# A change to a kernel

A Trainium2 kernel in raw Bass. Each change is traced through the code before it is run; then its result is given, and at the end why.

## The inputs

From the reference program:

~~~python
kernel_name = 'mk_metaformer_d4_conv_nhwc256_r2_9624d7'
~~~

The reference program's inputs, by name, type and shape:

~~~text
x: float32 [8, 32, 32, 128]
L0_conv_w1: float32 [128, 16]
L0_conv_b1: float32 [16]
L0_conv_w2: float32 [16, 128]
L0_conv_b2: float32 [128]
L0_conv_gamma: float32 [128]
L0_conv_beta: float32 [128]
L0_conv_moving_mean: float32 [128]
L0_conv_moving_var: float32 [128]
L0_ffn_gate_w: float32 [128, 8]
L0_ffn_gate_b: float32 [8]
L0_ffn_w1: float32 [8, 128, 512]
L0_ffn_b1: float32 [8, 512]
L0_ffn_w2: float32 [8, 512, 128]
L0_ffn_b2: float32 [8, 128]
L1_conv_W1: float32 [128, 32]
L1_conv_b1: float32 [32]
L1_conv_W2: float32 [32, 72]
L1_conv_b2: float32 [72]
L1_ffn_Wg: float32 [128, 8]
L1_ffn_bg: float32 [8]
L1_ffn_W1: float32 [8, 128, 512]
L1_ffn_b1: float32 [8, 512]
L1_ffn_W2: float32 [8, 512, 128]
L1_ffn_b2: float32 [8, 128]
L2_conv_base_weight: float32 [128, 128]
L2_conv_spline_weight: float32 [128, 128, 9]
L2_conv_spline_scaler: float32 [128, 128]
L2_conv_bn_base_gamma: float32 [128]
L2_conv_bn_base_beta: float32 [128]
L2_conv_bn_base_mean: float32 [128]
L2_conv_bn_base_var: float32 [128]
L2_conv_bn_spline_gamma: float32 [128]
L2_conv_bn_spline_beta: float32 [128]
L2_conv_bn_spline_mean: float32 [128]
L2_conv_bn_spline_var: float32 [128]
L2_ffn_gate_w: float32 [128, 8]
L2_ffn_gate_b: float32 [8]
L2_ffn_W1: float32 [8, 128, 256]
L2_ffn_b1: float32 [8, 256]
L2_ffn_W2: float32 [8, 256, 128]
L2_ffn_b2: float32 [8, 128]
L3_conv_W: float32 [128, 128]
L3_ffn_gate_w: float32 [128, 16]
L3_ffn_gate_b: float32 [16]
L3_ffn_w1: float32 [16, 128, 256]
L3_ffn_w2: float32 [16, 128, 256]
L3_ffn_w3: float32 [16, 256, 128]
~~~

## The kernel

This version passes the check below. Parts that the changes do not touch are left out, as marked.

~~~python
from contextlib import ExitStack
import numpy as np
import concourse.bass as bass
from concourse import mybir
ALU = mybir.AluOpType
ACT = mybir.ActivationFunctionType
AX = mybir.AxisListType
F32 = mybir.dt.float32
BF16 = mybir.dt.bfloat16
I32 = mybir.dt.int32
P = 128
C = 128
B, HH, WW = 8, 32, 32
IMG = HH * WW
N = B * IMG
NT = N // P
TPB = IMG // P
# ... lines 18 to 23 left out
FFN = [
    dict(E=8, F=512, K=1, over_chosen=False, act=ACT.Relu, gated=False, capacity=1280, guard=True),
# ... lines 26 to 32 left out
        self.base = 0
class Chain:
    def __init__(self, eng, sem, before):
        self.eng, self.sem, self.before, self.n = eng, sem, before, 0
    def note(self, ins):
        self.n += 1
        ins.then_inc(self.sem.h, 1)
    def settle(self):
        self.eng.wait_ge(self.sem.h, self.before + self.n)
    def link(self, ins):
        self.note(ins)
        self.settle()
# ... lines 45 to 66 left out
class Core:
    def __init__(self, nc, ctx, ins, out):
# ... lines 69 to 74 left out
        self.ch = sb("channel_major", [P, B * 34 * 34])
        self.rows0 = sb("rows_first_choice", [P, NT, ROW])
        self.rows1 = sb("rows_second_choice", [P, NT, ROW])
        self.wts = sb("expert_weights", [P, 12288])
        self.ps = ctx.enter_context(nc.psum_tensor("psum", [P, 8, BANK], F32))
# ... lines 80 to 93 left out
        self.eps3, self.eps5, self.eps6, self.eps7 = (self.eps[:, j:j + 1] for j in range(4))
# ... lines 95 to 164 left out
def finish_stats(dve, k, ch, tiles=slice(0, NT)):
# ... lines 166 to 169 left out
    ch.note(dve.tensor_tensor(var4, col(1), col(4), ALU.subtract))
# ... lines 171 to 174 left out
    ch.link(dve.scalar_tensor_tensor(out=var4, in0=spare, scalar=4.0 / C, in1=var4, op0=ALU.mult, op1=ALU.add))
def norm_mixer(k, layer):
# ... lines 177 to 185 left out
    def when(name, n):
        return s[name].h, s[name].base + n
    with ExitStack() as ctx, nc.Block() as block:
# ... lines 189 to 206 left out
        def _(dve):
            if layer == 0:
                dve.memset(k.ch[:], 0.0).then_inc(s["border_cleared"].h, 1)
            for b in range(B):
                ch = Chain(dve, s["norm_step"], s["norm_step"].base + b * per)
# ... lines 212 to 220 left out
            ch = Chain(dve, s["norm_step"], s["norm_step"].base + B * per)
# ... lines 222 to 224 left out
            dve.reciprocal(k.rstd[:], k.rstd[:]).then_inc(s["rstd_ready"].h, 1)
# ... lines 226 to 228 left out
            for b in range(B):
                for t in (b * TPB + j for j in range(TPB) if j % 4 != 3):
                    ins = dve.tensor_scalar(k.xn[:, t, :], k.x[:, t, :], k.mean[:, t:t + 1], k.rstd[:, t:t + 1],
                                            ALU.subtract, ALU.mult)
# ... lines 233 to 245 left out
        def _(act):
            act.wait_ge(*when("norm_step", B * per + STAT_OPS))
            act.activation(k.rstd[:], k.var4[:], ACT.Sqrt, bias=k.eps6, scale=0.25).then_inc(s["root_ready"].h, 1)
# ... lines 249 to 251 left out
            def normalise(b):
                for t in range(b * TPB + 3, (b + 1) * TPB, 4):
                    ins = act.activation(k.xn[:, t, :], k.x[:, t, :], ACT.Identity, scale=k.rstd[:, t:t + 1],
                                         bias=k.var4[:, t:t + 1])
                ins.then_inc(s["norm_rest"].h, 1)
            def keep(b):
# ... lines 258 to 261 left out
                else:
                    ins = act.activation(k.ch[:, b * IMG:(b + 1) * IMG], turned.rearrange("p a n -> p (a n)"), ACT.Copy)
# ... lines 264 to 289 left out
class Router:
    BANK_A, BANK_B = 6, 7
    def __init__(self, k, layer, ctx, mixed, mixed_ready, room=None, scalar_norm=False, halves=None, folded=None):
# ... lines 293 to 324 left out
        self.turned = sb("turned_rows", [P, IMG])
# ... lines 326 to 354 left out
    def when(self, name, n):
        return self.s[name].h, self.s[name].base + n
# ... lines 357 to 419 left out
    def reset(self, dve):
        k, E, lo = self.k, self.E, self.first_tiles
        ch = Chain(dve, self.s["route_reset"], self.s["route_reset"].base)
# ... lines 423 to 437 left out
    def add_half(self, dve, b, h):
        k = self.k
        ch = Chain(dve, self.s["add_step"], self.s["add_step"].base + b * self.stat_ops + h * (1 + TPB // 2))
# ... lines 441 to 447 left out
    def add(self, dve, b):
# ... lines 449 to 454 left out
        ch = Chain(dve, self.s["add_step"], self.s["add_step"].base + b * self.stat_ops)
# ... lines 456 to 467 left out
    def norm(self, dve, b):
        k, tiles = self.k, slice(b * TPB, (b + 1) * TPB)
        dve.wait_ge(*self.when("route_root", b + 1))
        dve.reciprocal(k.rstd[:, tiles], k.rstd[:, tiles]).then_inc(self.s["route_rstd"].h, 1)
        dve.wait_ge(*self.when("route_rstd", b + 1))
        for t in range(b * TPB, (b + 1) * TPB):
            ins = dve.tensor_scalar(k.rows0[:, t, 0:C], k.x[:, t, :], k.mean[:, t:t + 1], k.rstd[:, t:t + 1],
                                    ALU.subtract, ALU.mult)
        ins.then_inc(self.s["rows_ready"].h, 1)
        self.address(dve, b)
    def invert(self, dve, b):
        k, tiles = self.k, slice(b * TPB, (b + 1) * TPB)
        dve.wait_ge(*self.when("route_root", b + 1))
        dve.reciprocal(k.rstd[:, tiles], k.rstd[:, tiles]).then_inc(self.s["route_rstd"].h, 1)
# ... lines 482 to 490 left out
    def choose(self, dve, b):
        k, E, K = self.k, self.E, self.K
        lg, lg2, oh, top, ex, msk = self.lg, self.lg2, self.oh, self.top, self.ex, self.msk
        ch = Chain(dve, self.s["choose_step"], self.s["choose_step"].base + b * self.choose_ops)
# ... lines 495 to 507 left out
        if K == 2:
# ... lines 509 to 512 left out
            ch.note(dve.tensor_tensor(ex[:, :, E], top[:, 2, :], top[:, 0, :], ALU.subtract))
        else:
            dve.tensor_copy(msk[:, 0:TPB, :], oh[0][:]).then_inc(self.s["chosen"].h, 1)
        ch.note(dve.tensor_tensor(ex[:, :, 0:E], lg[:], self.over_e(top[:, 0, :]), ALU.subtract))
        assert ch.n == self.choose_ops, ch.n
    def place(self, dve, b):
# ... lines 519 to 521 left out
        ch = Chain(dve, self.s["place_step"], self.s["place_step"].base + b * self.place_ops)
# ... lines 523 to 539 left out
        ch.link(dve.reciprocal(w0, wsum[:, 0, :]))
# ... lines 541 to 555 left out
        ch.note(dve.scalar_tensor_tensor(out=self.seg_tmp[:, 0, 0:n], in0=here, scalar=mine, in1=self.seg_step[:, 0:n],
                                         op0=ALU.is_le, op1=ALU.mult, accum_out=tile))
        ch.link(dve.scalar_tensor_tensor(out=self.seg_tmp[:, 1, 0:n], in0=here, scalar=mine, in1=jumps,
                                         op0=ALU.is_le, op1=ALU.mult, accum_out=row))
# ... lines 560 to 562 left out
    def plan_first(self, dve):
        k, E = self.k, self.E
        whole = self.seg_len[:, 0:E]
        ch = Chain(dve, self.s["plan_step"], self.s["plan_step"].base)
# ... lines 567 to 574 left out
    def plan_second(self, dve):
        k, E, n = self.k, self.E, 2 * self.E
        whole, start, jump = self.seg_len[:, 0:E], self.seg_start, self.seg_jump
        ch = Chain(dve, self.s["plan_step"], self.s["plan_step"].base + self.plan_ops)
# ... lines 579 to 586 left out
        ch.note(dve.tensor_tensor(self.seg_len[:, E:n], self.ntf[:], whole, ALU.subtract))
        ch.link(dve.scalar_tensor_tensor(out=start[:, E:n], in0=whole, scalar=float(P), in1=start[:, 0:E], op0=ALU.mult,
                                         op1=ALU.add))
        ch.note(dve.tensor_tensor_scan(self.seg_end[:], self.seg_ones[:], self.seg_len[:], 0.0, ALU.mult, ALU.add))
        ch.link(dve.tensor_tensor(jump[:], start[:, 1:n + 1], start[:, 0:n], ALU.subtract))
        ch.link(dve.scalar_tensor_tensor(out=jump[:], in0=self.seg_len[:], scalar=float(-P), in1=jump[:], op0=ALU.mult,
                                         op1=ALU.add))
# ... lines 594 to 601 left out
    def root(self, act, b):
        k, tiles = self.k, slice(b * TPB, (b + 1) * TPB)
        act.wait_ge(*self.when("add_step", (b + 1) * self.stat_ops))
        act.activation(k.rstd[:, tiles], k.var4[:, tiles], ACT.Sqrt, bias=k.eps5,
                       scale=0.25).then_inc(self.s["route_root"].h, 1)
    def normalise(self, act, b):
        k = self.k
        act.wait_ge(*self.when("route_rstd", 2 * b + 2))
        for t in range(b * TPB, (b + 1) * TPB):
            ins = act.activation(k.rows0[:, t, 0:C], k.x[:, t, :], ACT.Identity, scale=k.rstd[:, t:t + 1],
                                 bias=k.var4[:, t:t + 1])
# ... lines 613 to 666 left out
def expert_weight_loads(k, layer):
    f = FFN[layer]
    E, F = f["E"], f["F"]
    _, _, w1, b1, w2, b2 = ffn_inputs(k, layer)
# ... lines 671 to 675 left out
    return [(first[:, :, 0:F], w1.rearrange("e c f -> c e f")),
            (first[:, :, F:2 * F], b1.rearrange("e c f -> c e f")),
# ... lines 678 to 692 left out
class Experts:
    PSX, PSH, PSY = 0, 2, 4
    HB = 4
    def __init__(self, k, layer, ctx, route):
# ... lines 697 to 703 left out
        self.b1, self.b2 = (None, None) if f["gated"] else (ffn_inputs(k, layer)[3], ffn_inputs(k, layer)[5])
# ... lines 705 to 726 left out
        if self.b2 is not None:
            self.b2rows, self.wb = room(0, E, C), room(0, 4, C)
            self.bcol = ctx.enter_context(nc.sbuf_tensor(f"bias_columns_{layer}", [P, E * J], F32))
    def when(self, name, n):
        return self.s[name].h, self.s[name].base + n
# ... lines 732 to 752 left out
    def sync_early(self, sp):
        if self.b1 is not None:
            sp.dma_start(self.bcol[:], self.b1.rearrange("e (j h) -> h (e j)", h=P),
# ... lines 756 to 837 left out
    def scalar(self, act):
# ... lines 839 to 845 left out
        def activate(t, u):
# ... lines 847 to 857 left out
            for j in range(self.J):
                cols = slice(j * P, (j + 1) * P)
                ins = act.activation(self.hs[:, u % self.HB, cols], k.ps[:, self.PSH + u % 2, cols], f["act"],
                                     bias=self.bcol[:, bass.ds(e * self.J + j, 1)])
# ... lines 862 to 889 left out
    def vector(self, dve):
# ... lines 891 to 919 left out
        def guard(t, u):
            clamped, odd, nan = (self.gm[:, 2 * j:2 * j + 2, :] for j in range(3))
            y, zeros = self.ys[:, u:u + 2, :], k.zeros[:].unsqueeze(1).to_broadcast([P, 2, C])
            ch = Chain(dve, self.s["guard_step"], self.s["guard_step"].base + t * 3)
            dve.wait_ge(*self.when("y_read", t + 2))
            ch.note(dve.tensor_scalar(clamped, y, 1e4, -1e4, ALU.min, ALU.max))
            ch.note(dve.scalar_tensor_tensor(out=odd, in0=y, scalar=0.0, in1=zeros, op0=ALU.mult, op1=ALU.not_equal))
            ch.note(dve.tensor_tensor(nan, y, y, ALU.not_equal))
            ch.settle()
            ch.note(dve.tensor_copy(self.carry[:, 0:1], k.zeros[:, 0:1]))
            ch.link(dve.copy_predicated(y, odd.bitcast(I32), clamped))
            ch.note(dve.tensor_copy(self.carry[:, 1:2], k.zeros[:, 0:1]))
            dve.copy_predicated(y, nan.bitcast(I32), zeros).then_inc(self.s["y_guarded"].h, 2)
            assert ch.n == 6
        add, norm, choose, place, plan = self.tail["dve"]
        def step(t, u, last):
            at = t if isinstance(t, int) else -1
            if not last and self.vector_copies:
                copy_weights(t + 1, (u + 1) % RING)
            if not last:
                copy_rows(t + 1, (u + 1) % RING)
            if at == add:
                route.add(dve, B - 1)
            if at == norm:
                (route.invert if route.scalar_norm else route.norm)(dve, B - 1)
            if at == choose:
                route.choose(dve, B - 1)
            if at == place:
                route.place(dve, B - 1)
            if at == plan:
                route.plan_second(dve)
            if self.gated:
                gate(t, u)
            if past(t, 2):
                scale(t - 2, (u - 2) % RING)
                if self.guard and u % 2:
                    guard(t - 3, (u - 3) % RING)
        dve.wait_ge(*route.when("table_loaded", 32))
        dve.wait_ge(self.s_row[0].h, self.s_row[0].base + 16)
        if self.vector_copies:
            self.weights_here(dve)
            copy_weights(0, 0)
        copy_rows(0, 0)
        self.tiles(dve, step)
        for t in (self.T - 2, self.T - 1):
            scale(t, t % RING)
        if self.guard:
            guard(self.T - 2, (self.T - 2) % RING)
    def gpsimd(self, pool):
        k, route, T = self.k, self.route, self.T
        last = pool.to_reg(N * self.K - 1)
        start = self.tail["send"]
        for t in range(T):
            u = t % RING
            if t == start:
                route.slots_known(pool, B - 1)
            if 0 <= t - start < TPB:
                route.send_tile(pool, B - 1, t - start)
            pool.wait_ge(*self.when("y_guarded" if self.guard else "y_read", t + 1))
            pool.indirect_dma_start(
                out=k.returned[0:N * self.K, :],
                out_offset=bass.IndirectOffsetOnAxis(ap=self.rt[:, u, C:C + 1].bitcast(I32), axis=0),
                in_=self.ys[:, u, :], in_offset=None, bounds_check=last, oob_is_err=False).then_inc(self.s_out[u].h, 16)
        for u in range(RING):
            pool.wait_ge(self.s_out[u].h, self.s_out[u].base + 16 * self.uses[u])
    def done(self):
        k, T = self.k, self.T
        k.advance(x_turned=T, x_copied=T, w_copied=0 if self.vector_copies else T, hidden_ready=T, act_ready=T,
                  y_ready=T, y_read=T, weights_loaded=self.loads)
        if self.gated:
            k.advance(gated_ready=T)
        if self.guard:
            k.advance(guard_step=3 * T, y_guarded=T)
        if self.b2 is not None:
            k.advance(bias_columns=16, bias_rows=16, bias_weighted=T)
        for r in range(RING):
            self.s_row[r].base += 16 * self.uses[r]
            self.s_out[r].base += 16 * self.uses[r]
def load_columns(sp, sem, dst, vectors):
    for j, v in enumerate(vectors):
        sp.dma_start(dst[:, j:j + 1], v.rearrange("(c a) -> c a", a=1)).then_inc(sem.h, 16)
def mixer_fractal(k):
# ... lines 1002 to 1008 stand in the diff
    slope_scale = 0.1 / LN2
    norm_scale = slope_scale * float(np.sqrt(5.0) * LN2)
    ch4 = k.ch[:].rearrange("p (b h w) -> p b h w", b=B, h=34)
    inner = ch4[:, :, 1:33, 1:33]
    slope = k.flat(k.rows0).rearrange("p (b n) -> p b n", b=B)[:, :, 0:IMG]
    energy = k.mixed.rearrange("p (b n) -> p b n", b=B)
    with ExitStack() as ctx, nc.Block() as block:
        def sb(name, shape, dt=F32):
            return ctx.enter_context(nc.sbuf_tensor(name, shape, dt))
        w = k.wts[:]
        taken = 0
        def grid(rows, cols):
            nonlocal taken
            at, taken = taken, taken + rows * cols
            return w[:, at:at + rows * cols].rearrange("p (h w) -> p h w", w=cols)
        wide2, s2, wide4, s4, wide8, s8 = (grid(r, c) for r, c in ((34, 33), (33, 37), (37, 35), (35, 43), (43, 39),
                                                                   (40, 40)))
        assert taken <= 9216
        log_store = sb("logs", [P, 4 * IMG + 8 * WW])
        logs = log_store[:, 0:4 * IMG].rearrange("p (a n) -> p a n", a=4)
        wide16 = log_store[:, 3 * IMG:].rearrange("p (h w) -> p h w", w=WW)
        s16 = wide16[:, 0:HH, :]
        minus = sb("minus_identity", [P, P])
        contrast = [k.ps[:, 2 * j:2 * j + 2, :].rearrange("p a n -> p (a n)") for j in range(3)]
        sqr = [w[:, 10240:11264], w[:, 11264:12288], w[:, 9216:10240]]
        vec = sb("mix_vectors", [P, 8])
        w1 = sb("squeeze_w", [P, RED])
        w2 = sb("excite_w", [RED, P])
        b1 = sb("squeeze_b", [RED, 1])
        rng = sb("range", [P, 2, B])
        rngall = sb("range_all", [P, 2, B])
        inv = sb("range_inverse", [P, B])
        lowest = sb("lowest", [P, B])
        sums = sb("slope_sums", [P, B])
        sq = sb("squeezed", [P, B])
        hid = sb("squeeze_hidden", [RED, B])
        exc = sb("excite", [P, B])
        bn = sb("bn_scale", [P, 4])
        def fold(pe, b):
            for t in range(TPB):
                pe.matmul(k.ps[:, 6 + t // 4, (t % 4) * P:(t % 4 + 1) * P], k.ident[:], k.x[:, b * TPB + t, :],
                          start=(t % 4 == 0), stop=False, skip_group_check=True)
            pe.wait_ge(*when("mix_excited", b + 1))
            for t in range(TPB):
                pe.matmul(k.ps[:, 6 + t // 4, (t % 4) * P:(t % 4 + 1) * P], logs[:, 2 + b % 2, t * P:(t + 1) * P],
                          k.ident[:], start=False, stop=False, skip_group_check=True)
            pe.wait_ge(*when("mix_used", b + 1))
            for t in range(TPB):
                ins = pe.matmul(k.ps[:, 6 + t // 4, (t % 4) * P:(t % 4 + 1) * P], energy[:, b, t * P:(t + 1) * P], minus[:],
                                start=False, stop=True, skip_group_check=True)
            return ins
        route = Router(k, 0, ctx, None, None, room=w[:, 8192:10024], scalar_norm=True, folded=fold)
        ex = Experts(k, 0, ctx, route)
        @block.sync
        def _(sp):
            load_columns(sp, s["mix_loaded"], vec, [i["L0_conv_b2"], i["L0_conv_gamma"], i["L0_conv_beta"],
                                                    i["L0_conv_moving_mean"], i["L0_conv_moving_var"]])
            sp.dma_start(w1[:], i["L0_conv_w1"]).then_inc(s["mix_loaded"].h, 16)
            sp.dma_start(w2[:], i["L0_conv_w2"]).then_inc(s["mix_loaded"].h, 16)
            sp.dma_start(b1[:], i["L0_conv_b1"].rearrange("(c a) -> c a", a=1)).then_inc(s["mix_loaded"].h, 16)
            sp.wait_ge(*when("mix_loaded", 16 * 8))
            sp.wait_ge(*when("mix_logs", 4 * B))
            ex.sync_early(sp)
            route.load_gate(sp)
            route.load_weights(sp)
            ex.sync(sp)
        BOX = 9
        PRE = 6
        def picture(v):
            return v.rearrange("p (h w) -> p h w", w=WW)
        @block.vector
        def _(dve):
            ch = Chain(dve, s["mix_v"], s["mix_v"].base)
            dve.tensor_scalar(minus[:], k.ident[:], -1.0, None, ALU.mult).then_inc(s["mix_minus"].h, 1)
# ... lines 1083 to 1088 stand in the diff
            ch.link(dve.reciprocal(inv[:], inv[:]))
            ch.link(dve.tensor_scalar(lowest[:], rngall[:, 1, :], -1.0, None, ALU.mult))
            assert ch.n == PRE
            def make_slope(b):
                dve.wait_ge(*when("mix_squares", 5 * b + 3))
                dve.scalar_tensor_tensor(out=slope[:, b, :], in0=contrast[0], scalar=3.0, in1=slope[:, b, :], op0=ALU.mult,
                                         op1=ALU.add, accum_out=sums[:, b:b + 1]).then_inc(s["mix_sim"].h, 1)
            def make_energy(b):
                c2 = Chain(dve, s["mix_energy"], s["mix_energy"].base + b * 3)
                dve.wait_ge(*when("mix_squares", 5 * b + 4))
                c2.link(dve.tensor_tensor(sqr[0], sqr[0], sqr[1], ALU.add))
                c2.link(dve.tensor_tensor(sqr[0], sqr[0], sqr[2], ALU.add))
                dve.wait_ge(*when("mix_squares", 5 * (b + 1)))
                c2.link(dve.tensor_tensor(energy[:, b, :], sqr[0], energy[:, b, :], ALU.mult))
            for b in range(B):
                ch = Chain(dve, s["mix_v"], s["mix_v"].base + PRE + b * BOX)
                if b == 0:
                    dve.wait_ge(*when("mix_zeroed", 1))
                ch.link(dve.tensor_scalar(inner[:, b], inner[:, b], lowest[:, b:b + 1], inv[:, b:b + 1],
                                          ALU.subtract, ALU.mult))
                def across(out, src, shift):
                    cols = out.shape[2]
                    ch.link(dve.tensor_tensor(out, src[:, :, 0:cols], src[:, :, shift:shift + cols], ALU.add))
                def down(out, src, shift):
                    rows = out.shape[1]
                    ch.link(dve.tensor_tensor(out, src[:, 0:rows, :], src[:, shift:shift + rows, :], ALU.add))
                across(wide2[:, 1:33, :], ch4[:, b, 1:33, :], 1)
                if b:
                    dve.wait_ge(*when("mix_logs", 4 * b - 3))
                down(s2[:, :, 2:35], wide2, 1)
                across(wide4[:, 2:35, :], s2, 2)
                if b:
                    dve.wait_ge(*when("mix_logs", 4 * b - 2))
                down(s4[:, :, 4:39], wide4, 2)
                if b:
                    make_slope(b - 1)
                across(wide8[:, 4:39, :], s4, 4)
                if b:
                    dve.wait_ge(*when("mix_logs", 4 * b - 1))
                down(s8[:, 0:39, 0:39], wide8, 4)
                if b:
                    dve.wait_ge(*when("mix_contrast", 3 * b))
                across(wide16, s8, 8)
                down(s16, wide16, 8)
                assert ch.n == BOX
# ... lines 1134 to 1166 stand in the diff
                assert c2.n == BLEND
                dve.tensor_tensor(at, logs[:, 0, :], logs[:, 1, :], ALU.mult).then_inc(s["mix_used"].h, 1)
                if b:
                    route.place(dve, b - 1)
            ex.vector(dve)
        @block.gpsimd
        def _(pool):
            pool.wait_ge(*when("mix_range", 1))
            pool.partition_all_reduce(rngall[:].rearrange("p a b -> p (a b)"), rng[:].rearrange("p a b -> p (a b)"), P,
                                      bass.bass_isa.ReduceOp.max).then_inc(s["mix_allmax"].h, 1)
            route.send_most(pool)
            ex.gpsimd(pool)
# ... lines 1179 to 1184 stand in the diff
                if b and j == 0:
                    act.wait_ge(*when("mix_contrast", 3 * b))
# ... lines 1187 to 1195 stand in the diff
                        act.activation(slope[:, b, :], contrast[1], ACT.Copy).then_inc(s["mix_squares"].h, 1)
            def square_slope(b):
                act.wait_ge(*when("mix_sim", b + 1))
                act.activation(energy[:, b, :], slope[:, b, :], ACT.Square, scale=norm_scale).then_inc(s["mix_squares"].h, 1)
            for b in range(B):
                if b:
                    squares(b - 1)
                for j in range(3):
                    log(b, j)
                if b:
                    square_slope(b - 1)
# ... lines 1207 to 1224 stand in the diff
                               bias=bn[:, 2:3]).then_inc(s["mix_sig"].h, 1)
                act.wait_ge(*when("mix_sig", 2 * b + 1))
                act.activation(slope[:, b, :], slope[:, b, :], ACT.Square, scale=norm_scale).then_inc(s["mix_sig"].h, 1)
                if b >= 2:
# ... lines 1229 to 1234 stand in the diff
                    route.keep_sum(act, b - 1)
                    route.root(act, b - 1)
# ... lines 1237 to 1242 stand in the diff
            ex.scalar(act)
        @block.tensor
        def _(pe):
            pe.wait_ge(*when("mix_minus", 1))
            plus = k.ident[:]
            terms = {1: ((plus, 2), (minus[:], 1)), 0: ((plus, 3), (minus[:], 0)),
                     2: ((plus, 3), (plus, 0), (minus[:], 2), (minus[:], 1))}
            for b in range(B):
                pe.wait_ge(*when("mix_logs", 4 * b + 3))
                if b:
                    pe.wait_ge(*when("mix_squares", 5 * b))
                    pe.wait_ge(*when("mix_sim", b))
                for n, (j, parts) in enumerate(terms.items()):
                    if n == 1:
                        pe.wait_ge(*when("mix_logs", 4 * b + 4))
                    for half in range(2):
                        for m, (weights, scale) in enumerate(parts):
                            ins = pe.matmul(k.ps[:, 2 * j + half, :], weights,
                                            logs[:, scale, half * BANK:(half + 1) * BANK],
                                            start=(m == 0), stop=(m == len(parts) - 1))
                    ins.then_inc(s["mix_contrast"].h, 1)
            pe.wait_ge(*when("mix_loaded", 16 * 8))
            pe.wait_ge(*when("mix_prep", 1))
            pe.wait_ge(*when("mix_squares", 5 * B))
            pe.matmul(k.ps[0:RED, 0, 0:B], w1[:], sq[:], start=True, stop=True).then_inc(s["mix_mm"].h, 1)
            pe.wait_ge(*when("mix_excite", 1))
            pe.matmul(k.ps[:, 1, 0:B], w2[:], hid[:], start=True, stop=True).then_inc(s["mix_mm"].h, 1)
            for b in range(B - 1):
                route.turn_back(pe, b)
                route.turn_rows(pe, b)
                route.gate(pe, b)
                route.rank(pe, b)
            ex.tensor(pe)
    ex.done()
    route.done()
def mixer_involution(k):
    nc, i = k.nc, k.ins
    RED = i["L1_conv_W1"].shape[1]
    TAPS = 9
    GROUPS = i["L1_conv_W2"].shape[1] // TAPS
    GC = C // GROUPS
    PER = 2 * TAPS
    names = ("inv_loaded", "inv_prep", "inv_bias", "inv_ones", "inv_hidden", "inv_part", "inv_rest", "inv_kernel", "inv_product",
             "inv_sum", "inv_stored")
    s = {n: k.sem(n) for n in names}
    loads = 16 * (4 * 2 + 2)
    PREP = 1 + 5 + 8 + 3 + 1
    def when(name, n):
        return s[name].h, s[name].base + n
    ch4 = k.ch[:].rearrange("p (b h w) -> p b h w", b=B, h=34)
    with ExitStack() as ctx, nc.Block() as block:
        def sb(name, shape, dt=F32):
            return ctx.enter_context(nc.sbuf_tensor(name, shape, dt))
        tail = slice(7 * TPB * ROW, 7 * TPB * ROW + 2 * BANK)
        hidden_parts = k.flat(k.rows0)[:, tail].bitcast(BF16).rearrange("p (x a n) -> p x a n", x=2, a=2)
        hid_a, hid_b = hidden_parts[:, 0], hidden_parts[:, 1]
        rest = sb("hidden_rest", [P, BANK])
        prods = [k.flat(k.rows1)[:, tail][:, 0:BANK], k.flat(k.rows1)[:, tail][:, BANK:2 * BANK]]
        used = 2 * FFN[1]["E"] * FFN[1]["F"]
        spans = k.wts[:, used:used + TAPS * C].bitcast(BF16).rearrange("p (x n) -> p x n", x=2)
        span_a, span_b = spans[:, 0], spans[:, 1]
        gather = k.wts[:, used + TAPS * C:used + 2 * TAPS * C].rearrange("p (t c) -> p t c", t=TAPS)
        left = used + 2 * TAPS * C
        mixed_first = k.wts[:, left:left + IMG]
        prods.append(k.wts[:, left + IMG:left + IMG + BANK])
        prods.append(sb("last_product", [P, BANK])[:])
        bias_row = k.flat(k.rows1)[0:1, 0:TAPS * C]
        def mixed(b):
            return mixed_first if b == 0 else k.ch[:, (b - 1) * 34 * 34:(b - 1) * 34 * 34 + IMG]
        route = Router(k, 1, ctx, mixed, lambda b: (s["inv_stored"], s["inv_stored"].base + 2 * (b + 1)))
        ex = Experts(k, 1, ctx, route)
        w1 = sb("reduce_w", [P, RED])
        w1r = sb("reduce_w_four_times", [P, 4, RED])
        w2 = sb("span_w", [P, GROUPS * TAPS])
        w2p = sb("span_w_parts", [P, 5, GROUPS * TAPS], BF16)
        b2row = sb("span_b_row", [1, GROUPS * TAPS])
        b1 = sb("reduce_b", [P, 1])
        b2 = sb("span_b", [P, TAPS])
        @block.sync
        def _(sp):
            for g in range(4):
                rows = slice(RED * g, RED * (g + 1))
                sp.dma_start(w2[rows, :], i["L1_conv_W2"]).then_inc(s["inv_loaded"].h, 16)
                sp.dma_start(b1[rows, :], i["L1_conv_b1"].rearrange("(c a) -> c a", a=1)).then_inc(s["inv_loaded"].h, 16)
# ... lines 1327 to 1393 left out
        def _(act):
            act.wait_ge(*when("inv_loaded", loads))
            def bias(b, half):
# ... lines 1397 to 1400 left out
                act.activation(hid_a[:, half, :], k.ps[:, 0, :], ACT.Identity, bias=b1[:]).then_inc(s["inv_part"].h, 1)
                act.wait_ge(*when("inv_part", 5 * h + 1))
                act.activation(hid_b[0:RED, half, :], hid_a[0:RED, half, :], ACT.Copy).then_inc(s["inv_part"].h, 1)
                act.wait_ge(*when("inv_rest", 3 * h + 1))
                act.activation(hid_b[RED:2 * RED, half, :], rest[RED:2 * RED, :], ACT.Copy).then_inc(s["inv_part"].h, 1)
                act.activation(hid_a[2 * RED:P, half, :], rest[2 * RED:P, :], ACT.Copy).then_inc(s["inv_part"].h, 1)
                act.activation(hid_b[2 * RED:3 * RED, half, :], rest[2 * RED:3 * RED, :], ACT.Copy).then_inc(s["inv_part"].h, 1)
# ... lines 1408 to 1411 left out
            bias(0, 0)
            for b in range(B):
                if b:
                    route.root(act, b - 1)
                bias(b, 1)
# ... lines 1417 to 1421 left out
                if b + 1 < B:
                    bias(b + 1, 0)
# ... lines 1424 to 1426 left out
        def _(dve):
            dve.wait_ge(*when("inv_loaded", loads))
            dve.tensor_copy(w1r[:], w1[:].unsqueeze(1).to_broadcast([P, 4, RED])).then_inc(s["inv_prep"].h, 1)
            ch = Chain(dve, s["inv_prep"], s["inv_prep"].base + 1)
            ch.link(dve.tensor_copy(w2p[:, 0, :], w2[:]))
            ch.link(dve.tensor_tensor(w2[:], w2[:], w2p[:, 0, :], ALU.subtract))
            ch.link(dve.tensor_copy(w2p[:, 1, :], w2[:]))
            ch.link(dve.tensor_tensor(w2[:], w2[:], w2p[:, 1, :], ALU.subtract))
            ch.link(dve.tensor_copy(w2p[:, 2, :], w2[:]))
            for x, parts in ((3, (0, 1, 0, 1)), (4, (2, 0, 2, 1))):
                for g, part in enumerate(parts):
                    rows = slice(RED * g, RED * (g + 1))
# ... lines 1439 to 1449 left out
            def leave(b, half):
# ... lines 1451 to 1454 left out
                dve.scalar_tensor_tensor(out=rest[:], in0=k.ps[:, 0, :], scalar=b1[:], in1=hid_a[:, half, :], op0=ALU.add,
                                         op1=ALU.subtract).then_inc(s["inv_rest"].h, 1)
            def third(b, half):
                dve.wait_ge(*when("inv_part", 5 * (2 * b + half) + 5))
                g1, g3 = slice(RED, 2 * RED), slice(3 * RED, P)
                dve.tensor_tensor(hid_b[g1, half, :], rest[g1, :], hid_b[g1, half, :], ALU.subtract).then_inc(s["inv_rest"].h, 1)
                dve.tensor_tensor(hid_b[g3, half, :], rest[g3, :], hid_a[g3, half, :], ALU.subtract).then_inc(s["inv_rest"].h, 1)
# ... lines 1462 to 1482 left out
def mixer_spline(k):
# ... lines 1484 to 1491 left out
    def when(name, n):
        return s[name].h, s[name].base + n
    with ExitStack() as ctx, nc.Block() as block:
# ... lines 1495 to 1501 left out
        vec = sb("spline_vectors", [P, 8])
        bn = sb("spline_bn", [P, 2, 4])
# ... lines 1504 to 1508 left out
        room = k.wts[:, used:used + 8 * IMG].rearrange("p (a n) -> p a n", n=IMG)
# ... lines 1510 to 1512 left out
        route = Router(k, 2, ctx, lambda b: k.ch[:, b * IMG:(b + 1) * IMG],
# ... lines 1514 to 1516 left out
        def _(sp):
            load_columns(sp, s["spl_loaded"], vec, [i[f"L2_conv_bn_{a}_{b}"] for a in ("base", "spline")
# ... lines 1519 to 1534 left out
        def _(dve):
            ch = Chain(dve, s["spl_v"], s["spl_v"].base)
# ... lines 1537 to 1544 left out
            ch.note(dve.tensor_tensor(slopes, spw[:, :, 5:9], spw[:, :, 1:5], ALU.subtract))
# ... lines 1546 to 1553 left out
            for j in range(2):
                g, bt, mn = (vec[:, 4 * j + a:4 * j + a + 1] for a in range(3))
                ch.link(dve.reciprocal(bn[:, j, 1:2], bn[:, j, 0:1]))
                ch.link(dve.tensor_tensor(bn[:, j, 1:2], bn[:, j, 1:2], g, ALU.mult))
                ch.link(dve.tensor_tensor(bn[:, j, 2:3], bn[:, j, 1:2], mn, ALU.mult))
                ch.link(dve.tensor_tensor(bn[:, j, 2:3], bt, bn[:, j, 2:3], ALU.subtract))
            ch.note(dve.scalar_tensor_tensor(out=level[:, 0:1], in0=level[:, 0:1], scalar=bn[:, 1, 1:2], in1=bn[:, 1, 2:3],
                                             op0=ALU.mult, op1=ALU.add))
            dve.tensor_scalar(combined[:].rearrange("p t c -> p (t c)"), combined[:].rearrange("p t c -> p (t c)"),
                              bn[:, 1, 1:2], None, ALU.mult).then_inc(s["spl_combined"].h, 1)
            ch.note(dve.tensor_reduce(rng[:, 0:1], k.ch[:, 0:N], AX.X, ALU.min))
            ch.link(dve.tensor_reduce(rng[:, 1:2], k.ch[:, 0:N], AX.X, ALU.max))
            ch.link(dve.tensor_tensor(rng[:, 1:2], rng[:, 1:2], rng[:, 0:1], ALU.subtract))
            ch.link(dve.tensor_scalar(rng[:, 1:2], rng[:, 1:2], 1e-7, None, ALU.add))
            ch.note(dve.reciprocal(rng[:, 2:3], rng[:, 1:2]))
            ch.link(dve.tensor_scalar(bend[:], bend[:], rng[:, 1:2], rng[:, 0:1], ALU.mult, ALU.add))
            k.spline_pre = ch.n
            def bends(b):
                if b >= 2:
                    dve.wait_ge(*when("spl_used", b - 1))
                for j in range(BENDS):
                    dve.tensor_scalar(basis(b)[:, j, :], k.ch[:, b * IMG:(b + 1) * IMG], bend[:, j:j + 1], 0.0,
                                      ALU.subtract, ALU.max).then_inc(s["spl_basis"].h, 1)
            def add_base(b):
# ... lines 1578 to 1580 left out
                dve.scalar_tensor_tensor(out=k.ch[:, b * IMG:(b + 1) * IMG], in0=both, scalar=level[:, 1:2],
# ... lines 1582 to 1584 left out
            dve.tensor_tensor(level[:, 1:2], level[:, 0:1], k.ps[:, 0, 0:1], ALU.subtract).then_inc(s["spl_level"].h, 1)
# ... lines 1586 to 1597 left out
        def _(act):
            act.wait_ge(*when("spl_loaded", 16 * 11))
            for j in range(2):
                act.activation(bn[:, j, 0:1], vec[:, 4 * j + 3:4 * j + 4], ACT.Sqrt, bias=k.eps3).then_inc(s["spl_root"].h, 1)
# ... lines 1602 to 1606 left out
            for b in range(B):
# ... lines 1608 to 1612 left out
                act.activation(silu[:, b % 2, :], k.ps[:, 0:2, :].rearrange("p a n -> p (a n)"), ACT.Silu, scale=bn[:, 0, 1:2],
                               bias=bn[:, 0, 2:3]).then_inc(s["spl_silu"].h, 1)
# ... lines 1615 to 1619 left out
        def _(pe):
# ... lines 1621 to 1626 left out
            def half(b, h):
                return k.ch[:, b * IMG + h * BANK:b * IMG + (h + 1) * BANK]
# ... lines 1629 to 1657 left out
def mixer_attention(k):
# ... lines 1659 to 1662 left out
    def when(name, n):
        return s[name].h, s[name].base + n
# ... lines 1665 to 1668 left out
    with ExitStack() as ctx, nc.Block() as block:
# ... lines 1670 to 1673 left out
        val = k.flat(k.rows1).rearrange("p (b n) -> p b n", b=B)[:, :, 0:IMG]
# ... lines 1675 to 1695 left out
        def _(act):
# ... lines 1697 to 1700 left out
            def root(b):
                v = ssq[:, b * TPB:(b + 1) * TPB]
                act.wait_ge(*when("att_norm", 2 * b + 1))
                act.activation(v, v, ACT.Sqrt).then_inc(s["att_root"].h, 1)
            def values(b, u):
# ... lines 1706 to 1709 left out
                act.activation(xft[:, b * IMG:(b + 1) * IMG], k.ps[:, 2 * u:2 * u + 2, :].rearrange("p a n -> p (a n)"),
# ... lines 1711 to 1719 left out
            for g in range(STEPS):
# ... lines 1721 to 1723 left out
                act.activation(rel[:, g % 3, :], k.ps[:, g % 4, :], ACT.Relu).then_inc(s["att_relu"].h, 1)
# ... lines 1725 to 1727 left out
        def _(dve):
# ... lines 1729 to 1735 left out
            for b in range(B):
# ... lines 1737 to 1743 left out
                dve.reciprocal(v, v).then_inc(s["att_norm"].h, 1)
# ... lines 1745 to 1760 left out
        def _(pe):
            pe.wait_ge(*when("att_loaded", 16))
            def values(b, u):
                if past(b, 2):
                    pe.wait_ge(*when("att_copied", b - 1))
                for t in range(TPB):
                    bank, at = 4 + 2 * u + t // 4, (t % 4) * P
                    ins = pe.matmul(k.ps[:, bank, at:at + P], xft[:, bass.ds(b * IMG + t * P, P)], w[:],
# ... lines 1769 to 1778 left out
            def sim(g):
# ... lines 1780 to 1782 left out
                pe.matmul(k.ps[:, g % 4, :], xft[:, b * IMG + j * P:b * IMG + (j + 1) * P],
                          xft[:, b * IMG + h * BANK:b * IMG + (h + 1) * BANK], start=True, stop=True).then_inc(s["att_sim"].h, 1)
# ... lines 1785 to 1862 left out
~~~

## The check

Each version is built for the chip and then run in the instruction-level simulator with its race detector on. The run must end, and the outputs must be finite and agree with the reference within bounds. A version can fail by a data race, a semaphore race, a deadlock, NaN or inf, wrong values, a read of memory that it has not written, or a refusal by the build. The simulator fills memory that was never written with NaN and refuses most reads of bytes that still belong to an earlier tile.

## Change 1, to the kernel above

~~~diff
--- before.py
+++ after.py
@@ -1002,7 +1002,7 @@
     nc, i = k.nc, k.ins
     RED = i["L0_conv_w1"].shape[1]
     names = ("mix_loaded", "mix_v", "mix_range", "mix_allmax", "mix_logs", "mix_contrast", "mix_squares", "mix_energy",
-             "mix_sq1", "mix_prep", "mix_zeroed", "mix_mm", "mix_excite", "mix_sig", "mix_root", "mix_excited", "mix_sim", "mix_used", "mix_minus")
+             "mix_sq1", "mix_bn", "mix_prep", "mix_zeroed", "mix_mm", "mix_excite", "mix_sig", "mix_root", "mix_excited", "mix_sim", "mix_used", "mix_minus")
     s = {n: k.sem(n) for n in names}
     def when(name, n):
         return s[name].h, s[name].base + n
@@ -1083,6 +1083,14 @@
             ch.note(dve.tensor_reduce(rng[:, 0, :], inner, AX.XY, ALU.max))
             ch.link(dve.tensor_reduce(rng[:, 1, :], inner, AX.XY, ALU.min))
             dve.tensor_scalar(rng[:, 1, :], rng[:, 1, :], -1.0, None, ALU.mult).then_inc(s["mix_range"].h, 1)
+            bnc = Chain(dve, s["mix_bn"], s["mix_bn"].base)
+            dve.wait_ge(*when("mix_loaded", 16 * 8))
+            dve.wait_ge(*when("mix_sq1", 1))
+            bnc.link(dve.reciprocal(bn[:, 1:2], bn[:, 0:1]))
+            bnc.link(dve.tensor_tensor(bn[:, 1:2], bn[:, 1:2], vec[:, 1:2], ALU.mult))
+            bnc.link(dve.tensor_tensor(bn[:, 2:3], bn[:, 1:2], vec[:, 3:4], ALU.mult))
+            bnc.note(dve.tensor_tensor(bn[:, 2:3], vec[:, 2:3], bn[:, 2:3], ALU.subtract))
+            bnc.note(dve.tensor_scalar(bn[:, 3:4], bn[:, 1:2], slope_scale, None, ALU.mult))
             dve.wait_ge(*when("mix_allmax", 1))
             ch.link(dve.tensor_tensor(inv[:], rngall[:, 0, :], rngall[:, 1, :], ALU.add))
             ch.link(dve.tensor_scalar(inv[:], inv[:], 1e-7, None, ALU.add))
@@ -1134,33 +1142,28 @@
                 if b:
                     make_energy(b - 1)
             make_slope(B - 1)
+            dve.wait_ge(*when("mix_sim", B))
+            dve.tensor_scalar(sq[:], sums[:], slope_scale / IMG, None, ALU.mult).then_inc(s["mix_prep"].h, 1)
             make_energy(B - 1)
-            ch = Chain(dve, s["mix_prep"], s["mix_prep"].base)
-            dve.wait_ge(*when("mix_sim", B))
-            dve.wait_ge(*when("mix_loaded", 16 * 8))
-            ch.link(dve.tensor_scalar(sq[:], sums[:], slope_scale / IMG, None, ALU.mult))
-            dve.wait_ge(*when("mix_sq1", 1))
-            ch.link(dve.reciprocal(bn[:, 1:2], bn[:, 0:1]))
-            ch.link(dve.tensor_tensor(bn[:, 1:2], bn[:, 1:2], vec[:, 1:2], ALU.mult))
-            ch.link(dve.tensor_tensor(bn[:, 2:3], bn[:, 1:2], vec[:, 3:4], ALU.mult))
-            ch.link(dve.tensor_tensor(bn[:, 2:3], vec[:, 2:3], bn[:, 2:3], ALU.subtract))
-            ch.link(dve.tensor_scalar(bn[:, 3:4], bn[:, 1:2], slope_scale, None, ALU.mult))
-            dve.wait_ge(*when("mix_excite", 2))
             route.reset(dve)
             BLEND = 3
             for b in range(B):
                 at, sig = energy[:, b, :], sqr[b % 2]
                 c2 = Chain(dve, s["mix_sim"], s["mix_sim"].base + B + b * BLEND)
-                dve.wait_ge(*when("mix_excited", b + 1))
-                if b:
-                    dve.wait_ge(*when("mix_used", b))
-                c2.note(dve.tensor_tensor(logs[:, 1, :], logs[:, 2 + b % 2, :], sig, ALU.subtract))
-                if b:
+                def difference():
+                    dve.wait_ge(*when("mix_excited", b + 1))
+                    if b:
+                        dve.wait_ge(*when("mix_used", b))
+                    c2.note(dve.tensor_tensor(logs[:, 1, :], logs[:, 2 + b % 2, :], sig, ALU.subtract))
+                if b:
+                    difference()
                     route.add(dve, b - 1)
                     route.invert(dve, b - 1)
                 dve.wait_ge(*when("mix_root", 2 * b + 2))
                 c2.link(dve.reciprocal(logs[:, 0, :], at))
                 dve.wait_ge(*when("mix_sig", 2 * b + 2))
+                if b == 0:
+                    difference()
                 c2.link(dve.tensor_tensor(logs[:, 0, :], slope[:, b, :], logs[:, 0, :], ALU.mult))
                 if b:
                     route.choose(dve, b - 1)
@@ -1179,6 +1182,8 @@
         @block.scalar
         def _(act):
             views = (s2[:, 1:33, 3:35], s4[:, 2:34, 6:38], s8[:, 4:36, 4:36], s16)
+            act.wait_ge(*when("mix_loaded", 16 * 8))
+            act.activation(bn[:, 0:1], vec[:, 4:5], ACT.Sqrt, bias=k.eps3).then_inc(s["mix_sq1"].h, 1)
             act.activation(w[:, 0:taken], k.zeros[:, 0:1].to_broadcast([P, taken]), ACT.Copy).then_inc(s["mix_zeroed"].h, 1)
             def log(b, j):
                 act.wait_ge(*when("mix_v", PRE + b * BOX + 1 + 2 * (j + 1)))
@@ -1187,9 +1192,9 @@
                 act.activation(logs[:, j, :].rearrange("p (h w) -> p h w", w=WW), views[j], ACT.Ln,
                                bias=k.eps7).then_inc(s["mix_logs"].h, 1)
             def squares(b):
-                if b:
-                    act.wait_ge(*when("mix_energy", 3 * b))
                 for j, scale in ((1, 0.5 ** 0.5), (0, 0.5 ** 0.5), (2, 0.5)):
+                    if b and j < 2:
+                        act.wait_ge(*when("mix_energy", 3 * b - 2 * j))
                     act.wait_ge(*when("mix_contrast", 3 * b + (1, 0, 2).index(j) + 1))
                     act.activation(sqr[j], contrast[j], ACT.Square, scale=scale).then_inc(s["mix_squares"].h, 1)
                     if j == 1:
@@ -1207,18 +1212,12 @@
                 log(b, 3)
             squares(B - 1)
             square_slope(B - 1)
-            act.wait_ge(*when("mix_loaded", 16 * 8))
-            act.activation(bn[:, 0:1], vec[:, 4:5], ACT.Sqrt, bias=k.eps3).then_inc(s["mix_sq1"].h, 1)
-            act.wait_ge(*when("mix_mm", 1))
-            act.activation(hid[:], k.ps[0:RED, 0, 0:B], ACT.Relu, bias=b1[:]).then_inc(s["mix_excite"].h, 1)
-            act.wait_ge(*when("mix_mm", 2))
-            act.activation(exc[:], k.ps[:, 1, 0:B], ACT.Sigmoid, bias=vec[:, 0:1]).then_inc(s["mix_excite"].h, 1)
-            act.wait_ge(*when("mix_energy", 3 * B))
-            act.wait_ge(*when("mix_prep", 6))
-            def gates(b):
+            def roots(b):
+                act.wait_ge(*when("mix_energy", 3 * (b + 1)))
                 act.activation(energy[:, b, :], energy[:, b, :], ACT.Sqrt).then_inc(s["mix_root"].h, 1)
                 act.wait_ge(*when("mix_root", 2 * b + 1))
                 act.activation(energy[:, b, :], energy[:, b, :], ACT.Identity, bias=k.eps7).then_inc(s["mix_root"].h, 1)
+            def gates(b):
                 if b >= 2:
                     act.wait_ge(*when("mix_used", b - 1))
                 act.activation(sqr[b % 2], slope[:, b, :], ACT.Sigmoid, scale=bn[:, 3:4],
@@ -1229,6 +1228,14 @@
                     act.wait_ge(*route.when("mix_turned", b - 1))
                 act.activation(picture(logs[:, 2 + b % 2, :]), inner[:, b], ACT.Copy,
                                scale=exc[:, b:b + 1]).then_inc(s["mix_excited"].h, 1)
+            roots(0)
+            act.wait_ge(*when("mix_mm", 1))
+            act.activation(hid[:], k.ps[0:RED, 0, 0:B], ACT.Relu, bias=b1[:]).then_inc(s["mix_excite"].h, 1)
+            act.wait_ge(*when("mix_bn", 5))
+            act.wait_ge(*when("mix_mm", 2))
+            act.activation(exc[:], k.ps[:, 1, 0:B], ACT.Sigmoid, bias=vec[:, 0:1]).then_inc(s["mix_excite"].h, 1)
+            act.wait_ge(*when("mix_excite", 2))
+            act.wait_ge(*when("mix_energy", 3 * B))
             gates(0)
             for b in range(B):
                 if b:
@@ -1237,6 +1244,7 @@
                     route.normalise(act, b - 1)
                     route.keep_rows(act, b - 1)
                 if b + 1 < B:
+                    roots(b + 1)
                     gates(b + 1)
                 if b:
                     route.exp(act, b - 1)
~~~

### Trace

1. The diff in order.
   - A new semaphore `mix_bn`.
   - On DVE, a five-op chain `bnc` on `bn` and `vec` moves before the `mix_allmax` wait.
   - The DVE tail computes `sq` before `make_energy(B - 1)` with one `mix_prep` increment. The old six-op chain and the `mix_excite` 2 wait go.
   - The blend puts `logs[:, 1]` in `difference()`, which comes later for b=0.
   - On ACT, the `bn[:, 0:1]` root moves to the block start.
   - `squares` replaces one `mix_energy` wait by two.
   - `gates` splits into `roots` (energy) and `gates`. `roots(0)`, `hid` and `exc` are reordered, and new waits on `mix_bn` 5 and `mix_excite` 2 appear.
   - `roots(b + 1)` goes before `gates(b + 1)`.

2. Start of the block. SP issues 5+3 DMAs, 128 counts in all, with no wait on another engine before them. ACT waits `mix_loaded` 128, then writes `bn[:, 0:1]` and raises `mix_sq1` to 1. DVE waits for both before `reciprocal(bn[:, 1:2], bn[:, 0:1])`. Can this cycle? ACT needs only DMA here, and DVE's `mix_zeroed` wait comes later, when ACT has already passed. No cycle. `vec` columns 1 to 4 are written by those DMAs, and `k.eps3` is the same operand the old position used.

3. Inside `bnc`: link to 1, link to 2, link to 3, note 4, note 5. Op 4 reads `bn[:, 2:3]` from op 3, which has settled. Op 5 reads `bn[:, 1:2]`, settled at 2, and writes column 3, while op 4 writes column 2. The Trainium skill warns that same-engine read-after-write on VectorE needs a semaphore, and each such pair has one. The two unsettled results are read only by ACT's gate sigmoid (`scale=bn[:, 3:4]`, `bias=bn[:, 2:3]`), behind `act.wait_ge(*when("mix_bn", 5))`. The total is exactly 5, so the wait covers both.

4. `squares(b)` against `make_energy(b - 1)`. That function's links take `mix_energy` from 3b-3 to 3b-2 (reads `sqr[0]`, `sqr[1]`), to 3b-1 (reads `sqr[2]`) and to 3b (reads `sqr[0]`).
   - b=1: j=1 waits 3·1-2=1 and overwrites `sqr[1]`, whose reader finished at 1. j=0 waits 3 and overwrites `sqr[0]`, finished at 3. j=2 has no wait of its own, but follows j=0 in the queue, so `sqr[2]` (free at 2) is safe.
   - b=4: waits are 10 and 12. b=7: 19 and 21. Both agree.
   - b=0: no wait and no earlier reader.

5. Does the earlier j=1 disturb `mix_squares` counting? ACT issues `square_slope(b - 1)` and `log(b, 3)` before `squares(b)`. The count 5b therefore contains all of b-1. DVE's wait for 5b may see 5b+1 or more, still after the needed event. `make_slope(b)` at 5b+3 still includes the `contrast[0]` read by ACT, because the order stays j=1, copy, j=0. PSUM banks 0 and 1 thus have one reader at a time.

6. `sq`. `make_slope(7)` raises `mix_sim` to 8; DVE waits 8, so every `sums` column has landed. One increment makes `mix_prep` 1. PE waits `mix_prep` 1, and the only other printed waiter, ACT's 6, is deleted. PE then waits `mix_squares` 40 before it writes bank 0. `contrast[0]` was read by ACT (inside 40) and by DVE (inside `mix_sim` 8, before the `sq` op). No bank conflict. The bank 1 matmul waits `mix_excite` 1.

7. ACT's tail: `roots(0)` waits `mix_energy` 3, then `mix_root` reaches 1 and 2. `hid` waits `mix_mm` 1; `exc` waits `mix_mm` 2. Is there a cycle? PE needs `mix_prep` 1 and `mix_squares` 40. DVE's `sq` needs only `mix_squares` 38, and 40 comes from `square_slope(7)`, which needs `mix_sim` 8. All are upstream of the tail. `make_energy(7)` then gives `mix_energy` 24, which ACT awaits before `gates(0)`, so `sqr[0]` and `sqr[1]` are free. `exc` is read after `mix_excite` 2, its own completion.

8. `roots(b + 1)` for b=0: waits 6, already met, and touches `energy[:, 1]`. `mix_root` is then 3 and 4. The self-wait `2 * b + 1` = 3 includes every increment issued so far. DVE waits `mix_root` 4 for blend 1. For b=7 the last trip gives 15 and 16. No other engine reads that energy slice in between, since `fold` for it needs `mix_used`.

9. Removed `mix_excite` 2 wait on DVE: what did it order? `route.reset` now runs right after `make_energy(7)`.
   - The room `w[:, 8192:10024]` overlaps `s8`. The grids total 1122+1221+1295+1505+1677+1600=8420 columns, so `s8` spans 6820 to 8420. It also overlaps `sqr[2]` at 9216.
   - The last ACT read of `s8` precedes `mix_logs` 32, which PE awaits before the contrasts that lead to `mix_squares` 40. DVE has waited 40. The `sqr[2]` reader is a settled link on DVE.
   - Neither `hid`, `exc`, `w1` nor `w2` lies in the room. The body of `reset` is left out, so its exact targets stay unseen.

10. Blend for b=0. `reciprocal(logs[:, 0, :], at)` now runs before `mix_excited` 1. Can PE still read `logs[:, 0]`? Its last contrast reads precede `mix_contrast` 24, hence `mix_squares` 40. `at` is ready at `mix_root` 2. The chain goes link 9, then `difference()` note 10, then link 11, base being 8, so `c2.n` ends at 3 = `BLEND`. `logs[:, 1]` has settled at 11 before the product reads it. `difference()` reads `sqr[0]` and `logs[:, 2]` after `mix_excited` 1, the last ACT op of the gate. For b=1 it is called at once, base 11, order as before. The closure uses the current `b`, `sig` and `c2`.

11. Do the extra `mix_sim` increments mislead anyone? ACT's largest wait is 8 and PE's is 7, both passed before count 9 can arise, since `mix_root` 2 follows `square_slope(7)` on ACT.

12. `logs[:, 2]` written by `gates(0)`: PE contrast readers are finished through `mix_squares` 40, upstream of `mix_mm` 1. `logs[:, 3]`, which shares bytes with `s16`, was last read by DVE and ACT before `mix_logs` 32 and by PE before `mix_squares` 40. All closed.

13. Every changed wait on the printed lines retains an order for its bytes, and no operand changes kind. The riskiest new access is ACT overwriting `sqr[1]` at `mix_energy` 3b-2, closed by the first link of `make_energy(b - 1)`. Next is the earlier `route.reset`, covered by `mix_squares` 40 as far as can be seen. The remaining doubt is the unprinted reset body and the one extra semaphore. The forecast is a pass.

Verdict before the run: it passes the check (chance of passing: 89 in 100).

### Result

The version passed the check. It also gave the right result on a Trainium2 chip.

## Why change 1 passed

A near version failed with a data race:

~~~text
RaceCondition: Single-core race (core 0)
WRITE(expert_weights) without proper synchronization with prior op READ(expert_weights) which is DVE instruction #169, but this WRITE is only synchronized with DVE instructions through #168.
Prior Instruction I-1525 : DVE TensorTensor wait:S[mix_squares]>=5 out=[dt.float32@rows_second_choice_set:[[8320, 128], [1, 1024]]] in=[dt.float32@expert_weights_set+10240:[[12288, 128], [1, 1024]], dt.float32@rows_second_choice_set:[[8320, 128], [1, 1024]]] op=AluOpType.mult  update:S[mix_energy]++1
[cut]
~~~

From that version to this one:

~~~diff
--- before.py
+++ after.py
@@ -1193,7 +1193,7 @@
                                bias=k.eps7).then_inc(s["mix_logs"].h, 1)
             def squares(b):
-                if b:
-                    act.wait_ge(*when("mix_energy", 3 * b - 1))
                 for j, scale in ((1, 0.5 ** 0.5), (0, 0.5 ** 0.5), (2, 0.5)):
+                    if b and j < 2:
+                        act.wait_ge(*when("mix_energy", 3 * b - 2 * j))
                     act.wait_ge(*when("mix_contrast", 3 * b + (1, 0, 2).index(j) + 1))
                     act.activation(sqr[j], contrast[j], ACT.Square, scale=scale).then_inc(s["mix_squares"].h, 1)
~~~

The place most easily broken is ACT's reuse of `sqr[0]`, `sqr[1]` and `sqr[2]` while DVE still computes the previous batch's energy. The three links of `make_energy(b - 1)` bring `mix_energy` to 3b-2 after reading `sqr[0]` and `sqr[1]`, to 3b-1 after reading `sqr[0]` and `sqr[2]`, and to 3b after the product reads `sqr[0]`. The line `act.wait_ge(*when("mix_energy", 3 * b - 2 * j))` gives 3b-2 before `sqr[1]` is overwritten and 3b before `sqr[0]` is. `sqr[2]` is written after j=0 on the same ACT queue, so it stands behind 3b too.

The near version waited once, for `3 * b - 1`, before all three squares. Its message names a DVE multiply reading `expert_weights_set+10240`, which is `sqr[0] = w[:, 10240:11264]`, with `wait:S[mix_squares]>=5`: the third link for batch 0. The write was synchronised only through #168, one instruction short of #169, which matches a wait for 2 where 3 is needed. The writer is not printed; likely it is ACT's j=0 square of batch 1.

The deciding rule comes from the code and the message: a buffer that another engine reads may be overwritten only behind a wait that covers its last reader, here the count raised by that reader. The chip run was also right.

The trace in hindsight. The forecast was right. Step 4 decided it: it matched each square with the last energy link that reads its buffer, and its counts recompute as 10 and 12 for b=4, 19 and 21 for b=7. It also states that `sqr[0]` is free only at 3b, the very count the near version lacked. Step 9 rested on the left-out body of `route.reset`, and step 13 carried that doubt and the extra semaphore forward. The result settles both for this version: the build accepted `mix_bn`, and the detector reported no race with the earlier reset.

To carry over. When one wait before a group of buffer writes is split or lowered, list for each buffer its last reader and the semaphore count that reader raises, and check the wait ahead of each write against it. A buffer used as a running sum, like `sqr[0]` here, is freed later than the inputs added into it.
